# A change to a kernel

A Trainium2 kernel in Tile for eight cores. Each change is traced through the code before it is run; then its result is given, and at the end why.

## The inputs

From the reference program:

~~~python
kernel_name = 'mk_flamingo_gated_d2_seqx_r4_02be8a'
~~~

The reference program's inputs, by name, type and shape, before any split over the cores:

~~~text
x: bfloat16 [4, 512, 256]
ctx_1024: bfloat16 [4, 64, 256]
g_xattn: bfloat16 [2]
g_ffn: bfloat16 [2]
L0_xattn_Wq: bfloat16 [256, 256]
L0_xattn_Wk: bfloat16 [256, 256]
L0_xattn_Wv: bfloat16 [256, 256]
L0_xattn_Wo: bfloat16 [256, 256]
L0_ffn_gate_w: bfloat16 [8, 256]
L0_ffn_W1: bfloat16 [8, 256, 1024]
L0_ffn_b1: bfloat16 [8, 1024]
L0_ffn_W2: bfloat16 [8, 1024, 256]
L0_ffn_b2: bfloat16 [8, 256]
L0_ffn_sW1: bfloat16 [256, 1024]
L0_ffn_sb1: bfloat16 [1024]
L0_ffn_sW2: bfloat16 [1024, 256]
L0_ffn_sb2: bfloat16 [256]
L1_xattn_Wq: bfloat16 [256, 256]
L1_xattn_bq: bfloat16 [256]
L1_xattn_Wk: bfloat16 [256, 256]
L1_xattn_bk: bfloat16 [256]
L1_xattn_Wv: bfloat16 [256, 256]
L1_xattn_bv: bfloat16 [256]
L1_xattn_ln_gamma: bfloat16 [256]
L1_xattn_ln_beta: bfloat16 [256]
L1_ffn_Wr: bfloat16 [256, 8]
L1_ffn_W1: bfloat16 [8, 256, 1024]
L1_ffn_b1: bfloat16 [8, 1024]
L1_ffn_W2: bfloat16 [8, 1024, 256]
L1_ffn_b2: bfloat16 [8, 256]
~~~

## The kernel

This version passes the check below.

~~~python
import concourse.bass as bass
import concourse.tile as tile
from concourse import mybir
from concourse.replica_groups import get_cc_xor_peer_info
F32 = mybir.dt.float32
BF = mybir.dt.bfloat16
U32 = mybir.dt.uint32
ALU = mybir.AluOpType
ACT = mybir.ActivationFunctionType
AX = mybir.AxisListType
I32 = mybir.dt.int32
PE, AC = mybir.EngineType.PE, mybir.EngineType.Activation
NE = 8
RING = 4
MINC = 48
EPS = 1e-5
WARM0 = 16
def input_shard_spec():
    return {
        "x": (("core_a", "core_b"), "hbm", None),
        "ctx_1024": (("core_a", "core_b"), None, None),
    }
def kernel(tc, ins, outs):
    nc = tc.nc
    out = outs[0]
    from contextlib import ExitStack
    with ExitStack() as st:
        cp = st.enter_context(tc.sbuf_pool(name="const", bufs=1))
        wk = st.enter_context(tc.sbuf_pool(name="work", bufs=2))
        hp = st.enter_context(tc.sbuf_pool(name="hid", bufs=3))
        ps = st.enter_context(tc.psum_pool(name="ps", bufs=1))
        def pst(shape, dt, tag, bufs):
            return ps.tile(shape, dt, name=tag, tag=tag, bufs=bufs)
        ones = cp.tile([128, 256], BF, name="ones")
        nc.vector.memset(ones[:], 1.0)
        def keep_warm(n, tag="Y", bufs=2):
            p = pst([128, 256], F32, tag, bufs)
            for _ in range(n):
                nc.tensor.matmul(p[:], lhsT=ones[:, 0:128], rhs=ones[:], start=True, stop=True)
        keep_warm(WARM0)
        ident = cp.tile([128, 128], BF, name="ident")
        nc.gpsimd.memset(ident[:], 0.0)
        nc.gpsimd.affine_select(out=ident[:], in_=ident[:], pattern=[[-1, 128]], compare_op=ALU.not_equal,
                                fill=1.0, base=0, channel_multiplier=1)
        gt = cp.tile([128, 4], BF, name="gt")
        nc.gpsimd.dma_start(out=gt[:, 0:2], in_=ins["g_xattn"][None, :].to_broadcast([128, 2]))
        x_bf = cp.tile([128, 2, 256], BF, name="x_bf")
        ctx_sb = cp.tile([64, 256], BF, name="ctx_sb")
        def loadw(nm, eng):
            t = cp.tile([128, 2, 256], BF, name=nm, tag="wnat", bufs=4)
            eng.dma_start(out=t[:], in_=ins[nm].rearrange("(k p) d -> p k d", p=128))
            return t
        wk0 = loadw("L0_xattn_Wk", nc.sync)
        nc.scalar.dma_start(out=ctx_sb[:], in_=ins["ctx_1024"].rearrange("b s d -> (b s) d"))
        nc.sync.dma_start(out=x_bf[:], in_=ins["x"].rearrange("b (i p) d -> p (b i) d", p=128))
        wv0 = loadw("L0_xattn_Wv", nc.scalar)
        wq0 = loadw("L0_xattn_Wq", nc.sync)
        wo0 = loadw("L0_xattn_Wo", nc.scalar)
        sW = cp.tile([128, 8, 512], BF, name="sW", tag="t8")
        sWf = sW[:].rearrange("p a b -> p (a b)")
        sW1 = sWf[:, 0:2048].rearrange("p (k f) -> p k f", k=2)
        sW2 = sWf[:, 2048:4096].rearrange("p (c d) -> p c d", c=8)
        nc.sync.dma_start(out=sW1, in_=ins["L0_ffn_sW1"].rearrange("(k p) f -> p k f", p=128))
        nc.sync.dma_start(out=sW2, in_=ins["L0_ffn_sW2"].rearrange("(c p) d -> p c d", p=128))
        rowsB = cp.tile([128, 128], BF, name="rowsB")
        nc.vector.memset(rowsB[:], 0.0)
        nc.scalar.dma_start(out=rowsB[10:18, :], in_=ins["L0_ffn_gate_w"][:, 0:128])
        nc.sync.dma_start(out=rowsB[18:26, :], in_=ins["L0_ffn_gate_w"][:, 128:256])
        nc.sync.dma_start(out=rowsB[0:8, :], in_=ins["L0_ffn_sb1"].rearrange("(c p) -> c p", p=128))
        b1 = [cp.tile([8, 1024], BF, name=f"b1_{l}") for l in range(2)]
        b2 = [cp.tile([9, 256], BF, name=f"b2_{l}") for l in range(2)]
        wall = {}
        def loadhalf(l, u, h):
            wall[l, u, h] = t = cp.tile([128, 4, 2048], BF, name=f"wall_{l}_{u}_{h}")
            src = ins[f"L{l}_ffn_W{u}"][4 * h:4 * h + 4]
            if u == 1:
                nc.sync.dma_start(out=t[:].rearrange("p e (k f) -> p (e k) f", k=2),
                                  in_=src.rearrange("e (k p) f -> p (e k) f", p=128))
            else:
                nc.sync.dma_start(out=t[:].rearrange("p e (c d) -> p (e c) d", c=8),
                                  in_=src.rearrange("e (c p) d -> p (e c) d", p=128))
        def load(t, src):
            nc.sync.dma_start(out=t, in_=src)
        bkb = cp.tile([64, 256], BF, name="bkb")
        bvb = cp.tile([64, 256], BF, name="bvb")
        gam = cp.tile([128, 256], BF, name="gam")
        bet = cp.tile([128, 256], BF, name="bet")
        wr = cp.tile([128, 2, 8], BF, name="wr")
        loadhalf(0, 1, 0)
        load(b1[0][:], ins["L0_ffn_b1"][:, :])
        wk1 = loadw("L1_xattn_Wk", nc.sync)
        wv1 = loadw("L1_xattn_Wv", nc.sync)
        load(bkb[:], ins["L1_xattn_bk"][None, :].to_broadcast([64, 256]))
        load(bvb[:], ins["L1_xattn_bv"][None, :].to_broadcast([64, 256]))
        wq1 = loadw("L1_xattn_Wq", nc.sync)
        loadhalf(0, 2, 0)
        load(b2[0][0:8, :], ins["L0_ffn_b2"][:, :])
        load(b2[0][8:9, :], ins["L0_ffn_sb2"][None, :])
        load(b1[1][:], ins["L1_ffn_b1"][:, :])
        load(gam[:], ins["L1_xattn_ln_gamma"][None, :].to_broadcast([128, 256]))
        load(bet[:], ins["L1_xattn_ln_beta"][None, :].to_broadcast([128, 256]))
        load(wr[:], ins["L1_ffn_Wr"].rearrange("(k p) e -> p k e", p=128))
        load(b2[1][0:8, :], ins["L1_ffn_b2"][:, :])
        loadhalf(0, 1, 1)
        loadhalf(0, 2, 1)
        for h in range(2):
            loadhalf(1, 1, h)
            loadhalf(1, 2, h)
        nc.gpsimd.dma_start(out=rowsB[8:10, :], in_=ins["L1_xattn_bq"].rearrange("(c p) -> c p", p=128))
        nc.gpsimd.dma_start(out=gt[:, 2:4], in_=ins["g_ffn"][None, :].to_broadcast([128, 2]))
        iota8 = cp.tile([128, 8], F32, name="iota8")
        nc.gpsimd.iota(iota8[:], pattern=[[1, 8]], base=0, channel_multiplier=0, allow_small_or_imprecise_dtypes=True)
        iotaP = cp.tile([128, 1], F32, name="iotaP")
        nc.gpsimd.iota(iotaP[:], pattern=[[0, 1]], base=0, channel_multiplier=1, allow_small_or_imprecise_dtypes=True)
        mhalf = cp.tile([128, 2], F32, name="mhalf")
        nc.gpsimd.memset(mhalf[:], -0.5)
        bm16 = cp.tile([128, 8, 16], F32, name="bm16")
        nc.gpsimd.memset(bm16[:], 1.0)
        nc.gpsimd.affine_select(out=bm16[:], in_=bm16[:], pattern=[[-16, 8], [0, 16]], compare_op=ALU.is_ge,
                                fill=0.0, base=0, channel_multiplier=1)
        nc.gpsimd.affine_select(out=bm16[:], in_=bm16[:], pattern=[[16, 8], [0, 16]], compare_op=ALU.is_ge,
                                fill=0.0, base=15, channel_multiplier=-1)
        iota1 = cp.tile([128, 256], BF, name="iota1")
        nc.gpsimd.iota(iota1[:], pattern=[[1, 256]], base=1, channel_multiplier=0, allow_small_or_imprecise_dtypes=True)
        upper = cp.tile([128, 128], BF, name="upper")
        nc.gpsimd.memset(upper[:], 1.0)
        nc.gpsimd.affine_select(out=upper[:], in_=upper[:], pattern=[[1, 128]], compare_op=ALU.is_gt,
                                fill=0.0, base=0, channel_multiplier=-1)
        DV = mybir.EngineType.DVE
        ordered = tc.manual_schedule(engines={PE, AC, DV})
        ordered.__enter__()
        warm = cp.tile([128, 1], F32, name="warm")
        nc.scalar.activation(warm[:], ones[:, 0:1], ACT.Gelu)
        tg = cp.tile([128, 4], F32, name="tg")
        tgh = cp.tile([128, 1], F32, name="tgh")
        def copy(eng, dst, src):
            (nc.vector.tensor_copy if eng == "v" else nc.scalar.copy)(dst, src)
        def transp(dst, src_list, eng, rows=128):
            n = len(src_list)
            p = pst([128, n, 128], BF, "tp", 2)
            for i, s in enumerate(src_list):
                nc.tensor.transpose(p[:, i, 0:rows], s, ident[0:rows, 0:rows])
            copy(eng, dst, p[:, :, 0:rows])
        def rstd(mv, nm):
            rs = cp.tile([128, 2], F32, name=f"rs_{nm}")
            ve = wk.tile([128, 2], F32, name="ve", tag="ve")
            nc.vector.tensor_scalar(ve[:], mv[:, :, 1], EPS, None, op0=ALU.add)
            nc.gpsimd.tensor_tensor(rs[:], ve[:], mhalf[:], op=ALU.pow)
            return rs
        def ln_stats(srcs, nm):
            mv = wk.tile([128, 2, 2], F32, name="mv", tag="mv")
            st6 = wk.tile([128, 2, 6], F32, name="bst", tag="bst")
            for i in range(2):
                nc.vector.bn_stats(st6[:, i, :], srcs[i])
            for i in range(2):
                nc.vector.bn_aggr(mv[:, i, :], st6[:, i, :])
            return mv, rstd(mv, nm)
        ctxT = cp.tile([128, 2, 64], BF, name="ctxT")
        transp(ctxT[:], [ctx_sb[:, 0:128], ctx_sb[:, 128:256]], "v", rows=64)
        def wT(w, e0, e1):
            t = cp.tile([128, 2, 256], BF, name="wT", tag="wT", bufs=3)
            for k in range(2):
                transp(t[:, k, :].rearrange("p (j o) -> p j o", j=2),
                       [w[:, j, 128 * k:128 * k + 128] for j in range(2)], e0 if k == 0 else e1)
            return t
        at16 = cp.tile([128, 8192], BF, name="at16", tag="t16")
        def proj(wt, tag):
            p = pst([128, 2, 64], F32, tag, 2)
            for j in range(2):
                for k in range(2):
                    nc.tensor.matmul(p[:, j, :], lhsT=wt[:, k, 128 * j:128 * j + 128], rhs=ctxT[:, k, :],
                                     start=(k == 0), stop=(k == 1))
            return p
        kbd, vbd = (at16[:, o:o + 1024].rearrange("p (j h s) -> p j h s", j=2, h=8) for o in (0, 1024))
        KW = at16[:, 2048:4096].rearrange("p (k j f) -> p k j f", k=2, j=2)
        VW = at16[:, 4096:6144].rearrange("p (q d) -> p q d", q=8)
        wk0T = wT(wk0, "v", "s")
        pk = proj(wk0T, "Y")
        mv, rs = ln_stats([x_bf[:, i, :] for i in range(2)], "a0")
        for j in range(2):
            nc.vector.tensor_tensor(kbd[:, j], pk[:, j, None, :].to_broadcast([128, 8, 64]),
                                    bm16[:, :, 0:1].to_broadcast([128, 8, 64]), op=ALU.mult)
        wv0T = wT(wv0, "s", "s")
        pv = proj(wv0T, "Y")
        vT = cp.tile([128, 2, 64], F32, name="vT")
        nc.scalar.copy(vT[:], pv[:])
        for j in range(2):
            nc.gpsimd.tensor_tensor(vbd[:, j], vT[:, j, None, :].to_broadcast([128, 8, 64]),
                                    bm16[:, :, 0:1].to_broadcast([128, 8, 64]), op=ALU.mult)
        xnk = cp.tile([128, 2, 256], BF, name="xn", tag="xn", bufs=2)
        xnT = cp.tile([128, 2, 256], BF, name="xnT", tag="xnT", bufs=2)
        for i in range(2):
            nc.vector.tensor_scalar(xnk[:, i, :], x_bf[:, i, :], mv[:, i, 0:1], rs[:, i:i + 1],
                                    op0=ALU.subtract, op1=ALU.mult)
        def make_KW(j):
            for k in range(2):
                p = pst([128, 512], F32, "A", 3)
                nc.tensor.matmul(p[:], lhsT=wq0[:, j, 128 * k:128 * k + 128], rhs=kbd[:, j].rearrange("p h s -> p (h s)"),
                                 start=True, stop=True)
                copy("v" if k == 0 else "s", KW[:, k, j, :], p[:])
        make_KW(0)
        for i in range(2):
            transp(xnT[:, :, 128 * i:128 * i + 128], [xnk[:, i, 0:128], xnk[:, i, 128:256]], "v" if i == 0 else "s")
        make_KW(1)
        wo0T = wT(wo0, "v", "v")
        nc.scalar.activation(tg[:, 0:2], gt[:, 0:2], ACT.Tanh)
        vsum = cp.tile([128, 2], F32, name="vsum")
        nc.vector.tensor_reduce(vsum[:], vT[:], axis=AX.X, op=ALU.add)
        vsb = cp.tile([128, 2, 128], BF, name="vsb")
        nc.vector.tensor_copy(vsb[:], vsum[:, :, None].to_broadcast([128, 2, 128]))
        nc.vector.tensor_scalar(tgh[:], tg[:, 0:1], 0.5, None, op0=ALU.mult)
        sgT = cp.tile([128, 8, 256], BF, name="sgT", tag="h4")
        def scores(q):
            p = pst([128, 2, 256], F32, "A", 3)
            for u in range(2):
                pr = 2 * q + u
                j, hh = pr // 4, pr % 4
                for k in range(2):
                    nc.tensor.matmul(p[:, u, :], lhsT=KW[:, k, j, 128 * hh:128 * hh + 128], rhs=xnT[:, k, :],
                                     start=(k == 0), stop=(k == 1))
            nc.scalar.activation(sgT[:, 2 * q:2 * q + 2, :], p[:], ACT.Tanh, scale=0.125)
        def values(q):
            p = pst([128, 2, 256], F32, "Y", 2)
            for u in range(2):
                pr = 2 * q + u
                j, hh = pr // 4, pr % 4
                nc.tensor.matmul(p[:, u, :], lhsT=vbd[:, j].rearrange("p h s -> p (h s)")[:, 128 * hh:128 * hh + 128],
                                 rhs=wo0T[:, j, :], start=True, stop=True)
            nc.vector.tensor_scalar(VW[:, 2 * q:2 * q + 2, :], p[:], tgh[:], None, op0=ALU.mult)
        x1 = cp.tile([128, 2, 256], F32, name="x1", tag="xres", bufs=2)
        ao2 = pst([128, 2, 256], F32, "acc", 1)
        ao = [ao2[:, i, :] for i in range(2)]
        def attend(q):
            for pr in (2 * q, 2 * q + 1):
                for i in range(2):
                    nc.tensor.matmul(ao[i], lhsT=sgT[:, pr, 128 * i:128 * i + 128], rhs=VW[:, pr, :],
                                     start=(pr == 0 and i == 0), stop=(pr == 7 and i == 1))
        scores(0)
        scores(1)
        values(0)
        scores(2)
        values(1)
        scores(3)
        values(2)
        attend(0)
        values(3)
        cB = pst([128, 256], F32, "tp", 2)
        for j in range(2):
            nc.tensor.matmul(cB[:], lhsT=vsb[:, j, :], rhs=wo0T[:, j, :], start=(j == 0), stop=(j == 1))
        xc = cp.tile([128, 2, 256], F32, name="xc", tag="xres", bufs=2)
        for i in range(2):
            nc.vector.scalar_tensor_tensor(xc[:, i, :], cB[:], tgh[:], x_bf[:, i, :], op0=ALU.mult, op1=ALU.add)
        attend(1)
        bTs = cp.tile([128, 128], F32, name="bTs")
        gateT = cp.tile([128, 2, 8], BF, name="gateT")
        transp(bTs[:, None, :], [rowsB[:]], "s")
        nc.gpsimd.tensor_copy(gateT[:], bTs[:, 10:26].rearrange("p (k e) -> p k e", k=2))
        bqT = cp.tile([128, 2], BF, name="bqT")
        nc.gpsimd.tensor_copy(bqT[:], bTs[:, 8:10])
        nc.scalar.activation(tg[:, 2:4], gt[:, 2:4], ACT.Tanh)
        attend(2)
        attend(3)
        def x_make0(i):
            nc.vector.tensor_tensor(x1[:, i, :], xc[:, i, :], ao[i], op=ALU.add)
        M1 = cp.tile([128, 2, 256], BF, name="M1")
        bqB = cp.tile([128, 256], F32, name="bqB")
        gamt = cp.tile([128, 256], F32, name="gamt")
        x1b = cp.tile([128, 2, 256], F32, name="x1b")
        late = []
        def l1_context():
            wts = []
            for nm, w in (("wk1T", wk1), ("wv1T", wv1)):
                t = cp.tile([128, 2, 256], BF, name="wT", tag="wT", bufs=3)
                for k in range(2):
                    transp(t[:, k, :].rearrange("p (j o) -> p j o", j=2),
                           [w[:, j, 128 * k:128 * k + 128] for j in range(2)], "s" if nm == "wk1T" else "v")
                    yield
                wts.append(t)
            kv1 = []
            for nm, wt, bb in (("k1", wts[0], bkb), ("v1", wts[1], bvb)):
                p = pst([64, 256], F32, "tp", 2)
                for k in range(2):
                    nc.tensor.matmul(p[:], lhsT=ctxT[:, k, :], rhs=wt[:, k, :], start=(k == 0), stop=(k == 1))
                t = cp.tile([64, 256], BF, name=nm)
                nc.vector.tensor_tensor(t[:], p[:], bb[:], op=ALU.add)
                kv1.append(t)
                yield
            yield
            kvp = pst([128, 2, 128], F32, "tp", 2)
            for j in range(2):
                nc.tensor.matmul(kvp[:, j, :], lhsT=kv1[0][:, 128 * j:128 * j + 128], rhs=kv1[1][:, 128 * j:128 * j + 128],
                                 start=True, stop=True)
            kvbd = cp.tile([128, 2, 128], BF, name="kvbd")
            for j in range(2):
                nc.vector.scalar_tensor_tensor(kvbd[:, j, :], kvp[:, j, :], 0.25, bm16[:].rearrange("p a b -> p (a b)"),
                                               op0=ALU.mult, op1=ALU.mult)
            yield
            yield
            for k in range(2):
                mp = pst([128, 256], F32, "tp", 2)
                for j in range(2):
                    nc.tensor.matmul(mp[:, 128 * j:128 * j + 128], lhsT=wq1[:, j, 128 * k:128 * k + 128],
                                     rhs=kvbd[:, j, :], start=True, stop=True)
                nc.vector.tensor_copy(M1[:, k, :], mp[:])
                nc.vector.tensor_tensor(M1[:, k, 128 * k:128 * k + 128], mp[:, 128 * k:128 * k + 128], ident[:], op=ALU.add)
                yield
            yield
            cs = pst([128, 256], F32, "tp", 2)
            for k in range(2):
                nc.tensor.matmul(cs[:], lhsT=ones[:, 0:128], rhs=M1[:, k, :], start=(k == 0), stop=(k == 1))
            for k in range(2):
                nc.vector.scalar_tensor_tensor(M1[:, k, :], cs[:], -1.0 / 256, M1[:, k, :], op0=ALU.mult, op1=ALU.add)
            yield
            bqp = pst([128, 2, 128], F32, "tp", 2)
            for j in range(2):
                nc.tensor.matmul(bqp[:, j, :], lhsT=bqT[:, j:j + 1].to_broadcast([128, 128]), rhs=kvbd[:, j, :],
                                 start=True, stop=True)
            nc.vector.tensor_copy(bqB[:], bqp[:].rearrange("p a b -> p (a b)"))
            nc.gpsimd.tensor_scalar(gamt[:], gam[:], tg[:, 1:2], None, op0=ALU.mult)
            bett = cp.tile([128, 256], F32, name="bett", tag="wnat", bufs=4)
            nc.gpsimd.tensor_scalar(bett[:], bet[:], tg[:, 1:2], None, op0=ALU.mult)
            for i in range(2):
                nc.gpsimd.tensor_tensor(x1b[:, i, :], x1[:, i, :], bett[:], op=ALU.add)
            yield
            every = cp.tile([128, 8, 512], BF, name="every", tag="t8")
            nc.gpsimd.memset(every[:].bitcast(F32), 0.0)
            late.append(every)
            yield
        hS = cp.tile([128, 8, 256], BF, name="hS", tag="h4")
        def moe(l, x_in, lag, x_make=None, extra=iter(())):
            def adv(g, n=1):
                for _ in range(n):
                    next(g, None)
            xn = cp.tile([128, 2, 256], BF, name="xn", tag="xn", bufs=2)
            xT = cp.tile([128, 2, 256], BF, name="xnT", tag="xnT", bufs=2)
            mv = wk.tile([128, 2, 2], F32, name="mv", tag="mv")
            for i in range(2):
                if x_make is not None:
                    x_make(i)
                st6 = wk.tile([128, 6], F32, name="bst", tag="bst")
                nc.vector.bn_stats(st6[:], x_in[:, i, :])
                nc.vector.bn_aggr(mv[:, i, :], st6[:])
                nc.vector.tensor_scalar(xn[:, i, :], x_in[:, i, :], mv[:, i, 0:1], None, op0=ALU.subtract)
                transp(xT[:, :, 128 * i:128 * i + 128], [xn[:, i, 0:128], xn[:, i, 128:256]], "s")
                if i == 0 and l == 0:
                    adv(extra, 2)
                    keep_warm(4)
                elif i == 0:
                    keep_warm(6)
            rs = rstd(mv, f"f{l}")
            if l == 1:
                keep_warm(4)
            rw = gateT if l == 0 else wr
            nb = 9 if l == 0 else 8
            def ct(shape, nm, dt=F32):
                return cp.tile(shape, dt, name=f"{nm}{l}")
            hAll = cp.tile([128, RING, 8, 256], BF, name="hAll", tag="t16")
            acc2 = pst([128, 2, 256], F32, "acc", 1)
            acc = [acc2[:, i, :] for i in range(2)]
            def shared():
                xs = cp.tile([128, 2, 256], BF, name="xs", tag="xnT", bufs=2)
                for i in range(2):
                    dg = wk.tile([128, 128], BF, name="dg", tag="dg")
                    nc.scalar.activation(dg[:], ident[:], ACT.Copy, scale=rs[:, i:i + 1])
                    p = pst([128, 2, 128], F32, "A", 3)
                    for k in range(2):
                        nc.tensor.matmul(p[:, k, :], lhsT=xn[:, i, 128 * k:128 * k + 128], rhs=dg[:], start=True, stop=True)
                    nc.scalar.copy(xs[:, :, 128 * i:128 * i + 128], p[:])
                    yield
                for c2 in range(4):
                    p = pst([128, 2, 256], F32, "A", 3)
                    for u in range(2):
                        c = 2 * c2 + u
                        for k in range(2):
                            nc.tensor.matmul(p[:, u, :], lhsT=sW1[:, k, 128 * c:128 * c + 128], rhs=xs[:, k, :],
                                             start=(k == 0), stop=(k == 1))
                    for u in range(2):
                        c = 2 * c2 + u
                        nc.scalar.activation(hS[:, c, :], p[:, u, :], ACT.Gelu, bias=bTs[:, c:c + 1])
                    yield
                for c in range(8):
                    for i in range(2):
                        nc.tensor.matmul(acc[i], lhsT=hS[:, c, 128 * i:128 * i + 128], rhs=sW2[:, c, :],
                                         start=(c == 0 and i == 0), stop=False)
                    yield
            gs = shared() if l == 0 else iter(())
            lp = pst([128, 2, 8], F32, "tp", 2)
            for i in range(2):
                for k in range(2):
                    nc.tensor.matmul(lp[:, i, :], lhsT=xT[:, k, 128 * i:128 * i + 128], rhs=rw[:, k, :],
                                     start=(k == 0), stop=(k == 1))
            adv(gs)
            keep_warm(0 if l == 0 else 8)
            mx = ct([128, 2, 8], "mx")
            mi = ct([128, 2, 8], "mi", U32)
            for i in range(2):
                nc.vector.max(mx[:, i, :], lp[:, i, :])
            for i in range(2):
                nc.vector.max_index(mi[:, i, :], mx[:, i, :], lp[:, i, :])
            m = ct([128, 2, 2, 8], "m", BF)
            nc.vector.tensor_tensor(m[:], iota8[:, None, None, :].to_broadcast([128, 2, 2, 8]),
                                    mi[:, :, 0:2, None].to_broadcast([128, 2, 2, 8]), op=ALU.is_equal)
            msum = ct([128, 2, 8], "msum", BF)
            nc.vector.tensor_tensor(msum[:], m[:, :, 0, :], m[:, :, 1, :], op=ALU.add)
            pp = pst([128, 3, 8], F32, "tp", 2)
            nc.tensor.matmul(pp[:, 2, :], lhsT=ones[:, 0:128], rhs=msum[:, 0, :], start=True, stop=False)
            nc.tensor.matmul(pp[:, 2, :], lhsT=ones[:, 0:128], rhs=msum[:, 1, :], start=False, stop=True)
            nc.tensor.matmul(pp[:, 0, :], lhsT=upper[:], rhs=msum[:, 0, :], start=True, stop=True)
            nc.tensor.matmul(pp[:, 1, :], lhsT=upper[:], rhs=msum[:, 1, :], start=True, stop=False)
            nc.tensor.matmul(pp[:, 1, :], lhsT=ones[:, 0:128], rhs=msum[:, 0, :], start=False, stop=True)
            adv(gs)
            bb = ct([128, 8, 8], "bb")
            bbp = pst([128, 8, 8], F32, "Y", 2)
            for c in range(8):
                nc.tensor.matmul(bbp[:, c, :], lhsT=b1[l][:, 128 * c:128 * c + 128], rhs=ident[0:8, 0:8], start=True, stop=True)
            copy("v" if l == 0 else "s", bb[:], bbp[:])
            dd = ct([128, 2, 1], "dd")
            nc.gpsimd.tensor_tensor(dd[:], mx[:, :, 0:1], mx[:, :, 1:2], op=ALU.subtract)
            nc.gpsimd.tensor_tensor(dd[:, :, 0], dd[:, :, 0], rs[:], op=ALU.mult)
            th = ct([128, 2, 1], "th")
            nc.scalar.activation(th[:], dd[:], ACT.Tanh, scale=0.5)
            ww = ct([128, 2, 2], "ww")
            nc.gpsimd.tensor_scalar(ww[:, :, 0:1], th[:], 0.5, 0.5, op0=ALU.mult, op1=ALU.add)
            nc.gpsimd.tensor_scalar(ww[:, :, 1:2], th[:], -0.5, 0.5, op0=ALU.mult, op1=ALU.add)
            pos1 = ct([128, 2, 8], "pos1")
            nc.vector.scalar_tensor_tensor(pos1[:], pp[:, 0:2, :], 1.0, msum[:], op0=ALU.add, op1=ALU.mult)
            cnt = ct([128, 8], "cnt")
            cols = ct([128, 8], "cols", I32)
            nc.vector.tensor_scalar(cols[:], pp[:, 2, :], float(MINC), None, op0=ALU.max)
            cols1 = ct([128, 8], "cols1", I32)
            nc.vector.tensor_scalar(cols1[:], pp[:, 2, :], 1.0, None, op0=ALU.max)
            off9 = ct([128, 9], "off9")
            nc.gpsimd.memset(off9[:, 0:1], 0.0)
            offi = ct([128, 8], "offi", I32)
            comb = cp.tile([128, 2, 9], BF, name=f"comb{l}")
            nc.gpsimd.memset(comb[:], 1.0)
            mw = ct([128, 2, 2, 8], "mw")
            nc.gpsimd.tensor_tensor(mw[:], m[:], ww[:, :, :, None].to_broadcast([128, 2, 2, 8]), op=ALU.mult)
            nc.gpsimd.tensor_tensor(comb[:, :, 0:8], mw[:, :, 0, :], mw[:, :, 1, :], op=ALU.add)
            adv(gs)
            ys = [pst([128, 2, 256], F32, "Y", 2) for _ in range(2)]
            for h in range(4):
                nc.tensor.matmul(ys[h // 2][:, h % 2, :], lhsT=ones[:, 0:128], rhs=ones[:], start=True, stop=True)
            if l == 1:
                keep_warm(5, "A", 3)
            def load(src, engines, lo, hi):
                return nc.values_load_multi_w_load_instructions(
                    src, engines=engines, min_val=lo, max_val=hi,
                    skip_runtime_bounds_check_because="counts and running counts of at most 256 and 512 choices")[1]
            def one_hot(e, marked=True):
                S = wk.tile([128, 2, 256], BF, name="S", tag="S", bufs=2)
                for i in range(2):
                    o, a = S[:, i, :], iota1[:]
                    if marked:
                        o, a = o.shape_from_register(dv1[e]), a.shape_from_register(dv1[e])
                    nc.vector.tensor_scalar(o, a, pos1[:, i, e:e + 1], rs[:, i:i + 1], op0=ALU.is_equal, op1=ALU.mult)
                return S
            pe1 = [nc.tensor.shape_register(e) for e in range(8)]
            ac1 = [nc.scalar.shape_register(e) for e in range(8)]
            dv1 = [nc.vector.shape_register(e) for e in range(8)]
            dv2 = [nc.vector.shape_register(8 + e) for e in range(8)]
            pe2 = [nc.tensor.shape_register(8 + e) for e in range(8)]
            S0 = one_hot(0, marked=False)
            nv = load(cols[0:1, 0:8], [PE, DV], MINC, 256)
            nw = load(cols1[0:1, 0:8], [PE, AC], 1, 256)
            def shapes(eng, regs, vals, e, tail=()):
                eng.move_shape(regs[e:e + 4], [[(1, vals[x]), *tail] for x in range(e, e + 4)])
            for e in (0, 4):
                shapes(nc.tensor, pe1, nv, e)
                shapes(nc.scalar, ac1, nw, e)
            shapes(nc.vector, dv2, nv, 0, [(256, 2)])
            cT = cp.tile([9, 2, 128], BF, name=f"cT{l}")
            def bias_rows():
                cTp = pst([9, 2, 128], BF, "tp", 2)
                for i in range(2):
                    nc.tensor.transpose(cTp[0:nb, i, :], comb[:, i, 0:nb], ident[:])
                nc.vector.tensor_copy(cT[0:nb], cTp[0:nb])
                yield
                for i in range(2):
                    nc.tensor.matmul(acc[i], lhsT=cT[0:nb, i, :], rhs=b2[l][0:nb, :], start=(l == 1 and i == 0), stop=False)
                yield
            gb = bias_rows()
            yc = [cp.tile([128, 768], BF, name=f"yc{l}_{h}", tag=f"yc{h}") for h in range(2)]
            ST = cp.tile([128, 4, 256], BF, name=f"ST{l}", tag="ST")
            ov = []
            def scatter_weights():
                nc.vector.tensor_copy(cnt[:], pp[:, 2, :])
                yield
                nc.vector.tensor_tensor_scan(off9[:, 1:9], cnt[:], cnt[:], 0.0, op0=ALU.add, op1=ALU.bypass)
                yield
                nc.vector.tensor_copy(offi[:], off9[:, 0:8])
                key = ct([128, 2, 8], "key")
                nc.vector.tensor_tensor(key[:], pos1[:], off9[:, None, 0:8].to_broadcast([128, 2, 8]), op=ALU.add)
                yield
                jk = ct([128, 2, 2, 8], "jk")
                nc.vector.tensor_tensor(jk[:], m[:], key[:, :, None, :].to_broadcast([128, 2, 2, 8]), op=ALU.mult)
                yield
                kk = ct([128, 2, 2, 2], "kk")
                nc.vector.tensor_reduce(kk[:, 0], jk[:], axis=AX.X, op=ALU.add)
                yield
                nc.vector.tensor_scalar(kk[:, 1], kk[:, 0], -256.0, None, op0=ALU.add)
                ov.extend(load(offi[0:1, 0:8], [DV, AC], 0, 512))
                yield
                Sws = [wk.tile([128, 2, 256], BF, name="Sw", tag="Sw", bufs=2) for _ in range(2)]
                def make(hf, i, eng):
                    tg2 = "swt" if eng is nc.gpsimd else "swd"
                    t1 = wk.tile([128, 256], BF, name=tg2, tag=tg2, bufs=1)
                    for k, o in ((0, Sws[hf][:, i, :]), (1, t1[:])):
                        eng.tensor_scalar(o, iota1[:], kk[:, hf, i, k:k + 1], ww[:, i, k:k + 1],
                                          op0=ALU.is_equal, op1=ALU.mult)
                    eng.tensor_tensor(Sws[hf][:, i, :], Sws[hf][:, i, :], t1[:], op=ALU.add)
                make(0, 0, nc.gpsimd)
                make(0, 1, nc.gpsimd)
                make(1, 0, nc.gpsimd)
                for _ in range(8):
                    yield
                make(1, 1, nc.vector)
                for _ in range(13):
                    yield
                for j in range(4):
                    STp = pst([128, 2, 128], BF, "tp", 2)
                    for i in range(2):
                        nc.tensor.transpose(STp[:, i, :], Sws[j // 2][:, i, 128 * (j % 2):128 * (j % 2) + 128], ident[:])
                    nc.vector.tensor_copy(ST[:, j, :], STp[:].rearrange("p i t -> p (i t)"))
                    yield
                    yield
            gw = scatter_weights()
            def w1_steps(e):
                hb = hAll[:, e % RING]
                S = S0 if e == 0 else one_hot(e)
                yield
                xg = pst([128, 2, 256], F32, "tp", 2)
                for h in range(2):
                    for i in range(2):
                        nc.tensor.matmul(xg[:, h, :].shape_from_register(pe1[e]), lhsT=xn[:, i, 128 * h:128 * h + 128],
                                         rhs=S[:, i, :].shape_from_register(pe1[e]), start=(i == 0), stop=(i == 1))
                xgT = wk.tile([128, 2, 256], BF, name="xgT", tag="xgT", bufs=2)
                nc.vector.tensor_copy(xgT[:].shape_from_register(dv2[e]), xg[:].shape_from_register(dv2[e]))
                yield
                for c2 in range(4):
                    p = pst([128, 2, 256], F32, "A", 3)
                    for u in range(2):
                        c = 2 * c2 + u
                        for k in range(2):
                            nc.tensor.matmul(p[:, u, :].shape_from_register(pe1[e]),
                                             lhsT=wall[l, 1, e // 4][:, e % 4, 1024 * k + 128 * c:1024 * k + 128 * c + 128],
                                             rhs=xgT[:, k, :].shape_from_register(pe1[e]), start=(k == 0), stop=(k == 1))
                    for u in range(2):
                        c = 2 * c2 + u
                        nc.scalar.activation(hb[:, c, :].shape_from_register(ac1[e]), p[:, u, :].shape_from_register(ac1[e]),
                                             ACT.Gelu, bias=bb[:, c, e:e + 1])
                    yield
            def w2_steps(e):
                hb = hAll[:, e % RING]
                y = ys[e % 2]
                for h in range(2):
                    for c in range(8):
                        o = 256 * c + 128 * h
                        nc.tensor.matmul(y[:, h, :].shape_from_register(pe2[e]), lhsT=wall[l, 2, e // 4][:, e % 4, o:o + 128],
                                         rhs=hb[:, c, :].shape_from_register(pe2[e]), start=(c == 0), stop=(c == 7))
                        if c % 2:
                            yield
                nc.vector.tensor_copy(yc[0][:, bass.ds(ov[e], 256)], y[:, 0, :])
                if e < 6:
                    nc.vector.tensor_copy(yc[1][:, bass.ds(ov[e], 256)], y[:, 1, :])
                else:
                    nc.scalar.copy(yc[1][:, bass.ds(ov[e], 256)], y[:, 1, :])
                yield
            g1 = [w1_steps(e) for e in range(8)]
            g2 = [w2_steps(e) for e in range(8)]
            adv(g1[0], 2)
            shapes(nc.vector, dv1, nv, 0)
            adv(g1[1])
            shapes(nc.vector, dv2, nv, 4, [(256, 2)])
            shapes(nc.vector, dv1, nv, 4)
            shapes(nc.tensor, pe2, nw, 0)
            shapes(nc.tensor, pe2, nw, 4)
            for _ in range(3):
                adv(gs)
                adv(extra)
            for t in range(8 + lag):
                b2i = t - lag
                for q in range(4):
                    if t < 8:
                        adv(g1[t])
                        adv(gs)
                    if l == 1 and t < 2:
                        for h in range(2 - t):
                            nc.tensor.matmul(ys[1][:, h, :], lhsT=ones[:, 0:128], rhs=ones[:], start=True, stop=True)
                    if q == 1 and t + 1 < 8:
                        adv(g1[t + 1])
                    if 0 <= b2i < 8:
                        adv(g2[b2i], 2)
                    if q == 2 and t + 2 < 8:
                        adv(g1[t + 2])
                    adv(gw)
                    if q % 2 == 0:
                        adv(extra)
                if 0 <= b2i < 8:
                    adv(g2[b2i])
                if t < 2:
                    adv(gb)
                    adv(gs, 4)
            adv(extra, 100)
            def slots(j):
                yt = pst([128, 256], BF, "tp", 2)
                for h in range(2):
                    nc.tensor.transpose(yt[:, 128 * h:128 * h + 128], yc[h][:, 128 * j:128 * j + 128], ident[:])
                ysb = wk.tile([128, 256], BF, name="ysb", tag="ysb", bufs=2)
                copy("v" if j % 2 == 0 else "s", ysb[:], yt[:])
                return ysb
            def scatter(j, ysb):
                for i in range(2):
                    nc.tensor.matmul(acc[i], lhsT=ST[:, j, 128 * i:128 * i + 128], rhs=ysb[:], start=False,
                                     stop=(j == 3 and i == 1))
            keep_warm(6, "A", 3)
            yb = [slots(0), slots(1)]
            keep_warm(3, "A", 3)
            for j in range(4):
                scatter(j, yb[j])
                if j < 2:
                    yb.append(slots(j + 2))
            return acc
        ctx = l1_context()
        keep_warm(5)
        acc = moe(0, x1, lag=2, x_make=x_make0, extra=ctx)
        x2h = cp.tile([128, 2, 256], BF, name="x2h", tag="xn", bufs=2)
        x2t = cp.tile([128, 2, 256], F32, name="x2t", tag="h4")
        x2b = cp.tile([128, 2, 256], F32, name="x2b", tag="xres", bufs=2)
        xT1 = cp.tile([128, 2, 256], BF, name="xnT", tag="xnT", bufs=2)
        pa = pst([128, 2, 256], F32, "A", 3)
        chain = tc.manual_schedule(engines={mybir.EngineType.Pool})
        chain.__enter__()
        for i in range(2):
            nc.vector.scalar_tensor_tensor(x2h[:, i, :], acc[i], tg[:, 2:3], x1[:, i, :], op0=ALU.mult, op1=ALU.add)
        for i in range(2):
            transp(xT1[:, :, 128 * i:128 * i + 128], [x2h[:, i, 0:128], x2h[:, i, 128:256]], "s")
        for i in range(2):
            for k in range(2):
                nc.tensor.matmul(pa[:, i, :], lhsT=xT1[:, k, 128 * i:128 * i + 128], rhs=M1[:, k, :],
                                 start=(k == 0), stop=(k == 1))
        keep_warm(30)
        mv, rs1 = ln_stats([x2h[:, i, :] for i in range(2)], "a1")
        for i in range(2):
            nc.scalar.activation(x2t[:, i, :], acc[i], ACT.Copy, scale=tg[:, 2:3])
            nc.gpsimd.tensor_tensor(x2b[:, i, :], x2t[:, i, :], x1b[:, i, :], op=ALU.add)
        w = [cp.tile([128, 256], F32, name="w", tag="wT", bufs=3) for i in range(2)]
        for i in range(2):
            nc.vector.scalar_tensor_tensor(w[i][:], pa[:, i, :], rs1[:, i:i + 1], bqB[:], op0=ALU.mult, op1=ALU.add)
        mv, rs2 = ln_stats([w[i][:] for i in range(2)], "b1")
        x3 = cp.tile([128, 2, 256], F32, name="x3", tag="xres", bufs=2)
        for i in range(2):
            nc.vector.scalar_tensor_tensor(w[i][:], w[i][:], mv[:, i, 0:1], gamt[:], op0=ALU.subtract, op1=ALU.mult)
        def x_make1(i):
            nc.vector.scalar_tensor_tensor(x3[:, i, :], w[i][:], rs2[:, i:i + 1], x2b[:, i, :], op0=ALU.mult, op1=ALU.add)
        chain.__exit__(None, None, None)
        acc = moe(1, x3, lag=2, x_make=x_make1)
        mine = cp.tile([128, 2, 256], BF, name="mine", tag="xnT", bufs=2)
        for i in range(2):
            nc.vector.scalar_tensor_tensor(mine[:, i, :], acc[i], tg[:, 3:4], x3[:, i, :], op0=ALU.mult, op1=ALU.add)
        ordered.__exit__(None, None, None)
        every = late[0]
        minef = mine[:].rearrange("p i d -> p (i d)")
        with tc.collective(replica_groups=[list(range(8))], shared_outs=[every[:]], sems=1) as cc:
            for arm in tc.SwitchCoreId([mybir.EngineType.Pool], n=128):
                rank = arm.logical % 8
                if rank:
                    to = get_cc_xor_peer_info(arm.logical, rank)
                    cc.remote_dma(every[:, rank, :], minef, remote_sem=cc.sems[0], pid=to.peer_pid,
                                  routing_id=to.peer_routing_id, dma_engine_mask=to.peer_dma_mask)
                else:
                    cc.wait_entry_barrier(synchronizes=[every[:]])
                    n = sum(bin(get_cc_xor_peer_info(arm.logical + r, r).peer_dma_mask).count("1") for r in range(1, 8))
                    cc.wait_inc(cc.sems[0], n, acquire=[every[:]])
        ov = out.rearrange("b (h i p) d -> p (b h) i d", h=2, p=128)
        nc.sync.dma_start(out=ov[:, 0], in_=mine[:])
        for q, (lo, hi) in enumerate(((1, 3), (3, 5), (5, 8))):
            (nc.scalar if q % 2 == 0 else nc.sync).dma_start(
                out=ov[:, lo:hi], in_=every[:, lo:hi, :].rearrange("p r (i d) -> p r i d", i=2))
~~~

## The check

Each version is built for the chip and then run in the instruction-level simulator with its race detector on. The run must end, and the outputs must be finite and agree with the reference within bounds. A version can fail by a data race, a semaphore race, a deadlock, NaN or inf, wrong values, a read of memory that it has not written, or a refusal by the build. The simulator fills memory that was never written with NaN and refuses most reads of bytes that still belong to an earlier tile. Tile gives a tile its slot at its first write; tiles of one tag take their slots in the order in which the code first writes them, while other ready work may be reordered; a deadlock over slots is found when the kernel is built.

## Change 1, to the kernel above

~~~diff
--- before.py
+++ after.py
@@ -1,3 +1,4 @@
+from concourse.dve_ops import TENSOR_SCALAR_MUL_SAT
 import concourse.bass as bass
 import concourse.tile as tile
 from concourse import mybir
@@ -33,6 +34,7 @@
             return ps.tile(shape, dt, name=tag, tag=tag, bufs=bufs)
         ones = cp.tile([128, 256], BF, name="ones")
         nc.vector.memset(ones[:], 1.0)
+        ysem = tc.alloc_semaphore("ysem", fresh=True)
         def keep_warm(n, tag="Y", bufs=2):
             p = pst([128, 256], F32, tag, bufs)
             for _ in range(n):
@@ -390,7 +392,7 @@
                     nc.tensor.matmul(lp[:, i, :], lhsT=xT[:, k, 128 * i:128 * i + 128], rhs=rw[:, k, :],
                                      start=(k == 0), stop=(k == 1))
             adv(gs)
-            keep_warm(0 if l == 0 else 8)
+            keep_warm(2 if l == 0 else 8)
             mx = ct([128, 2, 8], "mx")
             mi = ct([128, 2, 8], "mi", U32)
             for i in range(2):
@@ -410,10 +412,13 @@
             nc.tensor.matmul(pp[:, 1, :], lhsT=ones[:, 0:128], rhs=msum[:, 0, :], start=False, stop=True)
             adv(gs)
             bb = ct([128, 8, 8], "bb")
-            bbp = pst([128, 8, 8], F32, "Y", 2)
+            bbp = pst([128, 8, 8], F32, "A", 3)
             for c in range(8):
                 nc.tensor.matmul(bbp[:, c, :], lhsT=b1[l][:, 128 * c:128 * c + 128], rhs=ident[0:8, 0:8], start=True, stop=True)
-            copy("v" if l == 0 else "s", bb[:], bbp[:])
+            if l == 1:
+                nc.scalar.copy(bb[:], bbp[:])
+            else:
+                keep_warm(1)
             dd = ct([128, 2, 1], "dd")
             nc.gpsimd.tensor_tensor(dd[:], mx[:, :, 0:1], mx[:, :, 1:2], op=ALU.subtract)
             nc.gpsimd.tensor_tensor(dd[:, :, 0], dd[:, :, 0], rs[:], op=ALU.mult)
@@ -461,6 +466,8 @@
             dv2 = [nc.vector.shape_register(8 + e) for e in range(8)]
             pe2 = [nc.tensor.shape_register(8 + e) for e in range(8)]
             S0 = one_hot(0, marked=False)
+            if l == 0:
+                nc.vector.tensor_copy(bb[:], bbp[:])
             nv = load(cols[0:1, 0:8], [PE, DV], MINC, 256)
             nw = load(cols1[0:1, 0:8], [PE, AC], 1, 256)
             def shapes(eng, regs, vals, e, tail=()):
@@ -480,7 +487,7 @@
                     nc.tensor.matmul(acc[i], lhsT=cT[0:nb, i, :], rhs=b2[l][0:nb, :], start=(l == 1 and i == 0), stop=False)
                 yield
             gb = bias_rows()
-            yc = [cp.tile([128, 768], BF, name=f"yc{l}_{h}", tag=f"yc{h}") for h in range(2)]
+            yc = cp.tile([128, 2, 768], BF, name=f"yc{l}", tag="yc")
             ST = cp.tile([128, 4, 256], BF, name=f"ST{l}", tag="ST")
             ov = []
             def scatter_weights():
@@ -499,7 +506,7 @@
                 nc.vector.tensor_reduce(kk[:, 0], jk[:], axis=AX.X, op=ALU.add)
                 yield
                 nc.vector.tensor_scalar(kk[:, 1], kk[:, 0], -256.0, None, op0=ALU.add)
-                ov.extend(load(offi[0:1, 0:8], [DV, AC], 0, 512))
+                ov.extend(load(offi[0:1, 0:8], [DV], 0, 512))
                 yield
                 Sws = [wk.tile([128, 2, 256], BF, name="Sw", tag="Sw", bufs=2) for _ in range(2)]
                 def make(hf, i, eng):
@@ -560,11 +567,9 @@
                                          rhs=hb[:, c, :].shape_from_register(pe2[e]), start=(c == 0), stop=(c == 7))
                         if c % 2:
                             yield
-                nc.vector.tensor_copy(yc[0][:, bass.ds(ov[e], 256)], y[:, 0, :])
-                if e < 6:
-                    nc.vector.tensor_copy(yc[1][:, bass.ds(ov[e], 256)], y[:, 1, :])
-                else:
-                    nc.scalar.copy(yc[1][:, bass.ds(ov[e], 256)], y[:, 1, :])
+                with tc.tile_critical(name=f"yc{l}_{e}", no_gpsimd_drain=True, done={(ysem, 1): [yc, y]}):
+                    nc.vector.custom_op(TENSOR_SCALAR_MUL_SAT, out=yc[:, :, bass.ds(ov[e], 256)].shape_from_register(dv2[e]),
+                                        in0=y[:].shape_from_register(dv2[e]), s0=1.0, s1=1.0, imm2=3.0e38).then_inc(ysem)
                 yield
             g1 = [w1_steps(e) for e in range(8)]
             g2 = [w2_steps(e) for e in range(8)]
@@ -605,7 +610,7 @@
             def slots(j):
                 yt = pst([128, 256], BF, "tp", 2)
                 for h in range(2):
-                    nc.tensor.transpose(yt[:, 128 * h:128 * h + 128], yc[h][:, 128 * j:128 * j + 128], ident[:])
+                    nc.tensor.transpose(yt[:, 128 * h:128 * h + 128], yc[:, h, 128 * j:128 * j + 128], ident[:])
                 ysb = wk.tile([128, 256], BF, name="ysb", tag="ysb", bufs=2)
                 copy("v" if j % 2 == 0 else "s", ysb[:], yt[:])
                 return ysb
~~~

### Trace

1. The diff, hunk by hunk.
 - An import of `TENSOR_SCALAR_MUL_SAT`, and `ysem = tc.alloc_semaphore("ysem", fresh=True)`: one new semaphore.
 - `keep_warm(2 if l == 0 else 8)`: for layer 0, two matmuls into a PSUM tile of tag "Y" (2 bufs).
 - `bbp` moves from tag "Y" to tag "A" (3 bufs). In layer 1 its copy stays on ScalarE. In layer 0 a `keep_warm(1)` stands in its place, and a VectorE copy follows `S0`.
 - `yc`: two `[128, 768]` tiles become one `[128, 2, 768]` tile, tag "yc".
 - `ov` is loaded for `[DV]` only.
 - Three copies from `y` become one custom op in a critical section, with `dv2[e]` as the shape of input and output.
 - `slots` reads `yc[:, h, 128 * j:128 * j + 128]`.

2. Tag "Y", layer 0. The old `keep_warm(0)` wrote nothing and so took no slot. The new one runs two matmuls of `ones`, with no reader afterwards. Can `keep_warm(2)`, `keep_warm(1)` and the two `ys` tiles block each other? A keep_warm tile is accessed only by TensorE and is free after its last matmul. TensorE therefore waits only on its own earlier work. It closes.

3. Tag "A", layer 0. `bbp` is 8·8·4 = 256 bytes per partition, within one bank. The first two `adv(gs)` calls write the two `xs` tiles, each emptied by `nc.scalar.copy(xs...)`. Then comes `bbp`, and the third `adv(gs)` writes c2=0, emptied by two Gelu activations. That is at most three unfinished tiles after the first `xs` tile goes. Does anything between `bbp` and its copy wait for a slot that only the copy frees? The VectorE work before it is `pos1`, `cols`, `cols1` and `S0`. These need `pp`, `msum`, `rs` and `iota1`, none of which comes from a later "A" tile. The activations for c2=0 use `bTs`, not `bb`. No cycle.

4. Reader of `bb`. `bias=bb[:, c, e:e + 1]` first occurs in `w1_steps(0)`. The third step of `g1[0]` comes in the main loop, since `adv(g1[0], 2)` covers only the first two. The copy `nc.vector.tensor_copy(bb[:], bbp[:])` stands before that in the code, so Tile has a write for the read to depend on. Layer 1 keeps its ScalarE copy. It closes.

5. `ov` on one engine. Its users were the VectorE copies and, for e ≥ 6, `nc.scalar.copy`. The latter is gone, and the remaining `bass.ds(ov[e], 256)` is in a VectorE instruction. No ScalarE reader is left.

6. Columns covered. Formerly 256 columns were copied per expert. Now `nv[e] = max(cnt, 48)` are. Take counts 70, 30, 60: offsets are 0, 70, 100. Expert 0 covers 0..69. Expert 1 covers 70..117, of which 100..117 are then rewritten by expert 2. Each range reaches at least the next offset, and the counts sum to 512, so the union over experts covers 0..511. The last range ends by 511+48 < 768. One half would be complete.

7. Source columns. `y` is written over `pe2[e]`, whose count is `nw = max(cnt, 1)`, while the op reads `nv`. For count 30, columns 30..47 were not written by expert e. Are they unwritten PSUM? No: `ys[h // 2][:, h % 2, :]` receives matmuls of `ones` over all 256 columns first, so they hold finite values. In `yc` the next expert overwrites them, or they lie past column 511. It closes.

8. The semaphore. `.then_inc(ysem)` adds 1 for each of the 16 sections, and every section gives `done={(ysem, 1): [yc, y]}`. Does 1 mean an increment or an absolute value? Only the absolute reading would let expert 1's wait be met by expert 0's increment. The defining code is not printed. This stays open and does not carry the verdict.

9. Legality of the operands. Input is PSUM fp32 and output SBUF bf16. The Trainium skill's PSUM page allows VectorE to read PSUM, and only one tensor input comes from there. The definition of the custom op is not printed. By the call, s0=1.0 with a huge bound amounts to a copy.

10. The shape of the new write. The register is filled by `eng.move_shape(regs[e:e + 4], [[(1, vals[x]), *tail] ...])` with `tail` = `[(256, 2)]`. What do the pairs mean? Access patterns in this code are [step, count] pairs: step 1 with count nv, then step 256 with count 2. The former uses agree: `xgT` and `xg` are `[128, 2, 256]`, whose outer step is exactly 256. The input `y` is also `[128, 2, 256]` and fits.

11. The output is `yc[:, :, bass.ds(ov[e], 256)]` from `[128, 2, 768]`, so the second half lies 768 elements after the first. The register says 256. Could the operand's own step prevail? The pair carries a step, which a bare count would not need. The Trainium skill's DMA page says that a destination walked through a DGE shape register may step partitions in later dims, which may point the same way for a DMA. For VectorE the skill does not say.

12. By hand with step 256. Expert 0, offset 0: half 0 goes to flat 0..69, half 1 to flat 256..325, not 768..837. Middle, offset 240, count 60: half 0 goes to 240..299, half 1 to 496..555. Last, offset 450, count 62: half 0 goes to 450..511, half 1 to 706..767. Since offsets are at most 512 and the last widths are small, no write reaches much past flat 768+48 unless the last count is 0.

13. The reader. `slots(0)` transposes `yc[:, 1, 0:128]`, flat 768..895. `slots(1)` to `slots(3)` read up to flat 1279. No instruction writes those bytes: `yc` has no memset, and the custom op is its only writer. Layer 0 gets there first, with a fresh tile of its own tag. Half 0 is damaged as well, since offset+256 lands on columns that the scatter uses, but the unwritten read is certain under this reading.

14. Remaining places. `dv2` registers 0–3 and 4–7 are filled before `w2_steps(0)`, so they are not stale. TensorE's next write into the same `ys` tile, expert e+2, is tied to `done` over `y`.

15. Weighing. The slot and coverage checks close. The decisive fault is the step of 256 in `dv2[e]` applied to a tile with half pitch 768. It leaves the second half of `yc` unwritten when `slots` reads it, on every schedule. A builder refusal of the mismatch, or NaN reported further on, are the nearby alternatives. The open meaning of `done` ranks below. A pass would need the operand's own step to prevail. The forecast is a read of never-written memory in layer 0.

Verdict before the run: it reads memory that it has not written, or goes out of bounds (chance of passing: 33 in 100).

### Result

The version produced NaN or inf.

~~~text
concourse.bass_interp.WorkerFailure: Worker process crashed during simulation: 1 (exit code 1), 2 (exit code 1), 3 (exit code 1), 4 (exit code 1), 5 (exit code 1), 6 (exit code 1), 7 (exit code 1), 8 (exit code 1)
Worker 1 raised bass_rust.NonfiniteError: tp_1220 has 16384 nan elements, 50%
(The other workers' errors are in this exception's `raised`, and on stderr.)
~~~

## Trying a fix

Step 13 found this fault, resting on steps 10 to 12: `dv2[e]` carries step 256 into `yc`, whose halves lie 768 apart. `tp_1220`, 16384 NaN, 50%, fits `yt` of 128 by 256 with its `yc[:, 1, ...]` half never written; it is likely the first `slots` tile.

~~~diff
--- before.py
+++ after.py
@@ -569,6 +569,6 @@
                             yield
                 with tc.tile_critical(name=f"yc{l}_{e}", no_gpsimd_drain=True, done={(ysem, 1): [yc, y]}):
-                    nc.vector.custom_op(TENSOR_SCALAR_MUL_SAT, out=yc[:, :, bass.ds(ov[e], 256)].shape_from_register(dv2[e]),
-                                        in0=y[:].shape_from_register(dv2[e]), s0=1.0, s1=1.0, imm2=3.0e38).then_inc(ysem)
+                    nc.vector.custom_op(TENSOR_SCALAR_MUL_SAT, out=yc[:, :, bass.ds(ov[e], 256)],
+                                        in0=y[:], s0=1.0, s1=1.0, imm2=3.0e38).then_inc(ysem)
                 yield
             g1 = [w1_steps(e) for e in range(8)]
~~~

Each operand now keeps its own half pitch, 768 in `yc` and 256 in `y`, and one op still moves both halves. All 256 source columns are finite after the `ones` matmuls; later experts overwrite the surplus, and offset 512 plus 256 ends at 768. The register shape is dropped because its step is the fault. Remaining risks are the meaning of `done` with a count of 1 over 16 increments, and how the custom op takes a dynamic offset. Chance of passing: 77 in 100.

The patched version passed the check.

The pass confirms that the register shape on the op was the fault; the patched version was not run on a chip. The patch cures it, but gives up the width `nv[e]` for 256 columns. Untested, a register of its own with outer step 768 for the output would mend it too. "later experts overwrite the surplus" is false for the last expert's surplus, from column 512 on, which nothing overwrites and `slots` never reads.

## Why change 1 failed

The rule comes from the code and the runs: a shape register holds [step, count] pairs, and its step replaces the operand's own. A register therefore serves only operands of its pitch.

Before the change these lines were safe because each half had its own `[128, 768]` tile and its own copy of 256 fixed columns, with no shape register.

On a chip (not run) the same addressing would feed leftover SBUF bytes into the output, so the harm is real.

The trace in hindsight. Steps 10 to 13 decided it, and here the never-written half of `yc` showed as NaN in `tp_1220`.

Step 12, "unless the last count is 0": with count 0 at offset 512 the second half ends at flat 815, so the bound holds there too.

Step 13, "No instruction writes those bytes": a last count below 48 writes from 768, at most to 815.

Step 13, "Half 0 is damaged as well": counts are at most 256, so the owner of any column from offset+256 is a later expert, whose half 0 rewrites it before `slots`.

Step 11's guess that the register's step prevails is borne out. Step 8's question caused no failure: the patched version kept `(ysem, 1)` with one increment in each section and passed, which fits a count of increments per section without proving it.

To carry over. When an access is merged over two halves and driven by a reused shape register, compare every step in the register with the pitch of each new operand, not only the counts.
